# A change to a kernel

A Trainium2 kernel in raw Bass. Each change is traced through the code before it is run; then its result is given, and at the end why.

## The inputs

From the reference program:

~~~python
kernel_name = 'mk_adj_preln_d4_adj_512_2d96b9'
~~~

The reference program's inputs, by name, type and shape:

~~~text
x: float32 [3327, 512]
adj: int32 [3327, 3327]
L0_gnn_W_self: float32 [512, 512]
L0_gnn_b_self: float32 [512]
L0_gnn_W_nb: float32 [512, 512]
L0_gnn_b_nb: float32 [512]
L0_gnn_W_comb: float32 [1024, 512]
L0_gnn_b_comb: float32 [512]
L1_gnn_W: float32 [8, 512, 64]
L1_gnn_a: float32 [8, 128]
L2_gnn_W: float32 [4, 128, 128]
L2_gnn_a: float32 [4, 256]
L3_gnn_W: float32 [512, 512]
L3_gnn_a1: float32 [512]
L3_gnn_a2: float32 [512]
~~~

## The kernel

This version passes the check below. Parts that the changes do not touch are left out, as marked.

~~~python
import concourse.bass as bass
from concourse import mybir
from contextlib import ExitStack
N, D, P = 3327, 512, 128
NT = 26
LAST = N - (NT - 1) * P
NEG = -9000000000000000.0
HEADS = [1, 8, 4, 1]
FP32 = mybir.dt.float32
I32 = mybir.dt.int32
BF16 = mybir.dt.bfloat16
FP16 = mybir.dt.float16
U32 = mybir.dt.uint32
ALU = mybir.AluOpType
ACT = mybir.ActivationFunctionType
AX = mybir.AxisListType
NK = 16
LROW = 20
NSEG = 5
SEG = 666
PART = SEG + 8
HALF = 256
ROW = 2 * HALF + 8
WIDE = 2 * HALF + 16
LOW = -1e30
GUESS = float(0x5F3759DF - (1 << 30) - (1 << 22))
TILES_WITH = [26, 25, 21, 16, 11, 7, 4, 2, 1, 1, 1, 1, 1, 1, 1]
SLOTS = [sum(t < n for n in TILES_WITH) for t in range(NT)]
TOTAL = sum(SLOTS)
ORDER = [23, 24, 21, 22, 19, 20, 17, 18, 16, 25, 14, 15, 12, 13, 11, 9, 10, 7, 8, 5, 6, 4, 0, 1, 2, 3]
FIRST = [sum(SLOTS[t] for t in ORDER[:s]) for s in range(NT + 1)]
NS = 32
FIRST_XV = 14
NX = 5
PAIRS = {1: 0, 2: 0, 3: 0, 4: 1, 5: 2, 6: 2, 7: 3, 8: 3, 15: 6}
def units(l, t):
    pairs = PAIRS[SLOTS[t]] if l == 1 else 0
    return [(2 * k, 2) for k in range(pairs)] + [(k, 1) for k in range(2 * pairs, SLOTS[t])]
def aided(l, t):
    return {15: 4, 8: 2, 7: 2, 6: 1, 5: 1, 4: 1}.get(SLOTS[t], 0) if l == 2 else 0
def aided_ahead(l, s):
    return sum(aided(i, t) for i in range(1, l + 1) for t in (ORDER if i < l else ORDER[:s]))
def units_ahead(l, s):
    return sum(len(units(i, t)) for i in range(1, l + 1) for t in (ORDER if i < l else ORDER[:s]))
def halvings(n):
    steps = []
    while n > 1:
        steps.append((n, min(n // 2, 2)))
        n -= steps[-1][1]
    return steps
class Signals(dict):
    def __init__(self, nc, ctx, prefix):
        super().__init__()
        self.nc, self.ctx, self.prefix = nc, ctx, prefix
    def __missing__(self, name):
        self[name] = self.ctx.enter_context(self.nc.semaphore(self.prefix + name))
        return self[name]
class Steps:
    def __init__(self, e, sem):
        self.e, self.sem, self.n = e, sem, 0
    def __call__(self, instruction):
        instruction.then_inc(self.sem, 1)
        self.n += 1
    def wait(self):
        if self.n:
            self.e.wait_ge(self.sem, self.n)
def rows(t):
    return min(P, N - t * P)
def pieces(t):
    return [(0, P)] if t < NT - 1 else [(0, 112), (112, LAST)]
def places():
    base, before, held, at = {}, {}, [None] * NS, 0
    for l in range(4):
        for s, t in enumerate(ORDER):
            if at + SLOTS[t] > NS:
                at = 0
            base[l, s] = at
            for k in range(SLOTS[t]):
                before[l, s, k] = held[at]
                held[at] = (l, s, k)
                at += 1
    return base, before
def dense(nc, ctx, g, dr):
    f, WE, st, ident = g["f"], g["WE"], g["small"], g["ident"]
    S = Signals(nc, ctx, "n_")
    ps, ps2 = g["psum"][:, 0, :], g["psum"][:, 1, :]
    brow, ones = g["brow"], g["ones"]
    hT = f(0, 4 * N).rearrange("p (k n) -> p k n", n=N)
    WH = f(13312, NT * D).rearrange("p (t o) -> p t o", o=D)
    base = 13312 * 2
    DB, U = f(base, N), f(base + 3328, N)
    ADJ = f(base + 6656, N).bitcast(I32)
    V = f(base + 9984, N)
    PT = f(base + 13312, NT * P).rearrange("p (t i) -> p t i", i=P)
    WDB = f(base + 13312, 4 * P).rearrange("p (k i) -> p k i", i=P)
    assert base + 13312 + NT * P <= g["arena_words"]
    XT, YT, VT, H, HT, BI = (f(base + D * k, D) for k in range(6))
    W = f(base + 3328, 4 * D).rearrange("p (k o) -> p k o", k=4)
    W2 = f(base + 3328 + 4 * D, 4 * D).rearrange("p (k o) -> p k o", k=4)
    columns = [(j, min(D, N - j)) for j in range(0, N, D)]
    groups = [(c, [(j, min(P, N - j * P)) for j in range(c, min(c + 4, NT))]) for c in range(0, NT, 4)]
    def got(e, name):
        e.wait_ge(S[name], 1)
        e.sem_clear(S[name])
    def step(e, name, instruction):
        instruction.then_inc(S[name], 1)
        e.wait_ge(S[name], 1)
        e.sem_clear(S[name])
    def sync(e):
        def at(i):
            return bass.ds(nc.s_assert_within(i * P - ((i + 7) >> 5), 0, N - P, skip_runtime_bounds_check_because="i < 26"), P)
        def move(dst, src, **how):
            e.dma_start(dst, src, **how).then_inc(S["moved"], 16)
            e.wait_ge(S["moved"], 16)
            e.sem_clear(S["moved"])
        def add_rows(l, i):
            move(XT, (dr["x"] if l <= 1 else dr["XS"][l - 2])[at(i), :])
            if l:
                move(YT, dr["Y"][at(i), :])
            if l == 1:
                move(VT, dr["V"][at(i), :])
            e.sem_inc(S["vector_turn"], 1)
            if l:
                got(e, "sync_turn")
                move((dr["out"] if l == 4 else dr["XS"][l - 1])[at(i), :], XT)
                if l < 4:
                    e.sem_inc(S["vector_turn"], 1)
        for l in range(4):
            NH, F = HEADS[l], D // HEADS[l]
# ... lines 130 to 166 left out
    def tensor(e):
        def product(w, n):
            for k in range(4):
                last = e.matmul(ps[:, 0:n], HT[:, k * P:(k + 1) * P], w(k), start=k == 0, stop=k == 3)
            return last
        for l in range(4):
            NH, F = HEADS[l], D // HEADS[l]
# ... lines 174 to 206 left out
    def vector(e):
        def v(instruction):
            step(e, "v_step", instruction)
# ... lines 210 to 225 left out
        for l in range(4):
            NH, F = HEADS[l], D // HEADS[l]
# ... lines 228 to 249 left out
            for h in range(NH):
                if l:
                    got(e, "vector_turn")
                    e.tensor_copy(WDB, WE[:, l - 1, :, h:h + 1].broadcast_to([P, 4, P])).then_inc(S["tensor_turn"], 1)
                    for q, (j, n) in enumerate(columns):
                        got(e, "vector_turn")
                        after = "tensor_turn" if q < len(columns) - 1 else "sync_turn"
                        e.tensor_copy(DB[:, j:j + n], ps[:, 0:n]).then_inc(S[after], 1)
                with e.Fori(0, NT):
# ... lines 259 to 274 left out
                    for c, js in groups:
                        got(e, "vector_turn")
                        full = [j for j, n in js if n == P]
                        last = e.tensor_copy(PT[:, c:c + len(full), :], ps[:, 0:len(full) * P].rearrange("p (t i) -> p t i", i=P))
                        for j, n in js[len(full):]:
                            last = e.tensor_copy(PT[0:n, j, :], ps[0:n, (j - c) * P:(j - c + 1) * P])
                        last.then_inc(S["tensor_turn"], 1)
# ... lines 282 to 285 left out
    def scalar(e):
        for l in range(4):
            with e.Fori(0, NT):
                if l == 3:
                    got(e, "scalar_turn")
                    e.activation(VT, VT, ACT.Exp).then_inc(S["vector_turn"], 1)
                got(e, "scalar_turn")
                e.activation(H, XT, ACT.Relu, bias=st[:, 9:10], scale=st[:, 8:9]).then_inc(S["tensor_turn"], 1)
            for h in range(HEADS[l] if l else 0):
                with e.Fori(0, NT):
                    got(e, "scalar_turn")
                    e.activation(U, U, ACT.Exp, bias=st[:, 11:12], accum_out=st[:, 10:11]).then_inc(S["vector_turn"], 1)
    return dict(sync=sync, tensor=tensor, vector=vector, scalar=scalar)
def edges(nc, ctx, g, dr):
    f, psum = g["f"], g["psum"]
    ident, WE = g["ident"], g["WE"]
    S = Signals(nc, ctx, "s_")
    g["flag_set"] = S["flag"]
    at = [0]
    def take(n, shape=None, dt=None):
        v = f(at[0], n)
        at[0] += n
        if dt is not None:
            v = v.bitcast(dt)
        return v if shape is None else v.rearrange(shape[0], **shape[1])
    by_tile = lambda n: ("p (t c) -> p t c", dict(t=NT))
    X = take(NT * D, ("p (t o) -> p t o", dict(o=D)))
    WLF = [take(4 * WIDE) for _ in range(2)]
    W0 = [w[:, 0:4 * D].rearrange("p (k o) -> p k o", k=4) for w in WLF]
    WL = [w.rearrange("p (k a o) -> p k a o", k=4, a=2) for w in WLF]
    R = take(NT * LROW, by_tile(LROW))
    lists_at = at[0]
    LR = take(NT * LROW, by_tile(LROW))
    IDX, IDP, NID = take(NT * NK, by_tile(NK), U32), take(NT * NK, by_tile(NK), U32), take(NT, None, U32)
    EMPTY = take(NT * NK, by_tile(NK))
    assert at[0] - lists_at >= NSEG * PART // 2
    MARK = [f(lists_at, NSEG * PART // 2).bitcast(FP16)]
    SM = take(2 * NT * 8, ("p (a t h) -> p a t h", dict(a=2, h=8)))
    COUNT, FOUND, DEG, RDEG, CAP = (take(NT) for _ in range(5))
    HS = take(4 * NT, ("p (k t) -> p k t", dict(k=4)))
    B3, ones16 = take(HALF, None, BF16), take(P // 2, None, BF16)
    UPPER = take(P)
    NCL = NK + 1
    CLASS = take(NCL)
    KIND, AHEAD, ONES = take(NCL * NT), take(NCL * NT + 1), take(NCL * NT)
    RANK, RANK8 = take(NT), take(NT * 8, ("p (t c) -> p t c", dict(c=8)))
    RANKI, TILEI, TILEF, ADDR = take(NT, None, I32), take(NT, None, I32), take(NT), take(NT, None, U32)
    PICK, COLUMN, CAND2, tmp16 = take(NSEG * 8, None, U32), take(NSEG * 8), take(NSEG * 8), take(NK)
    START, EIGHT = take(NSEG), take(4, None, FP16)
    ST6, MV = take(NT * 6, ("p (t c) -> p t c", dict(c=6))), take(NT * 2, ("p (t c) -> p t c", dict(c=2)))
    RS, NM, HV, TT = take(NT), take(NT), take(NT), take(NT)
    hsum, mrow, fl, LONE = take(4), take(ROW), take(5), take(NT - 1)
    small = [take(20) for _ in range(2)]
    HH = [take(D) for _ in range(2)]
    H, SQ = HH
    HT = [take(D, ("p (k i) -> p k i", dict(k=4))) for _ in range(2)]
    WO = [take(WIDE) for _ in range(2)]
    ring = at[0]
    GB = take(NS * WIDE, ("p (n o) -> p n o", dict(o=WIDE)))
    after = at[0]
# ... lines 346 to 349 left out
    ADJ = [take(NSEG * SEG)]
    TO = [WO[0][:, 0:D], WO[1][:, 0:D], take(D), take(D)]
    PARTS = [v[0:1, 0:HALF].bitcast(BF16) for v in (KIND, AHEAD, take(HALF))]
    assert at[0] <= after
    at[0] = after
    AB = [f(after + D * n, D) for n in range(6)]
    ADJ = [take(NSEG * SEG), take(NSEG * SEG), ADJ[0]]
    assert at[0] <= g["arena_words"], at[0]
    at[0] = after
    XV = [take(2 * D) for _ in range(NX)]
    E = [take(NK * 8) for _ in range(2)]
    most, rden = take(16), take(16)
    ROWS = WO + [v[:, 0:WIDE] for v in XV[0:2]]
    Y = [take(D) for _ in range(2)]
# ... lines 364 to 368 left out
    p_num = [psum[:, 2, :], psum[:, 3, :], psum[:, 0, :]]
    p_wh, p_sc = [psum[:, b:b + 2, 0:HALF + 8] for b in (6, 4)], psum[:, 5, 0:16]
    first = [(1.7, ("turn", 0))] + [(3.5, ("mix", 0, k)) for k in range(4)] + [(3.5, ("bias", 0))]
    second = [(1.7, ("turn", 1))] + [(3.5, ("mix", 1, k)) for k in range(4)] + [(4.4, ("bias", 1))]
    own_work = [(1.95, ("own", t, part)) for t in range(NT) for part in range(2)]
    work = first + own_work[:8] + second + own_work[8:]
    total, spent = sum(w for w, _ in work), 0.0
    JOBS = [[] for _ in range(NT + 1)]
# ... lines 377 to 380 left out
    BANKS = [("turn", 0), ("mix", 0), ("turn", 1), ("mix", 1), ("turn", 3)]
    GROUPS = [(0, 5), (5, 13), (13, NT)]
    NORMS = {2: 0, 4: 1, 10: 2}
    BASE, BEFORE = places()
    SETS, SET_OF, at_set = {}, {}, 0
    for l in (1, 2, 3):
        s = 0
        while s < NT:
            t, n = ORDER[s], SLOTS[ORDER[s]]
            c = 2 if ORDER[s + 1:s + 2] == [t + 1] and SLOTS[t + 1] == n and BASE[l, s + 1] == BASE[l, s] + n else 1
            for i in range(c):
                SET_OF[l, s + i] = (at_set, i, c)
            SETS[at_set] = (l, s, c)
            at_set, s = at_set + 1, s + c
    XV_AFTER = [next(r for r in range(max(s, FIRST_XV), NT) if r == NT - 1
                     or NT * (FIRST[r + 1] - FIRST[FIRST_XV]) >= (s - 2) * (TOTAL - FIRST[FIRST_XV])) for s in range(NT)]
    STEP_OF_LAST = ORDER.index(NT - 1)
    SETUP = dict(ident=2, xpad=3, mark=9, eight=10, start=11, id=13, upper=15, mrow=20, ones=21, we=22, ones16=23, classes=24, line=25,
                 sm=26, cap=26 + len(set(SLOTS)))
    def bank(kind, which, k):
        return 4 * BANKS.index((kind, which)) + k
    def wait_pieces(e, name, t, n):
        e.wait_ge(S[name + "_0"], 16 * n)
        if t == NT - 1:
            e.wait_ge(S[name + "_1"], 16)
    def start_pieces(e, name, t, dst, src):
        for q, (a, b) in enumerate(pieces(t)):
            e.dma_start(dst(a, b), src(a, b)).then_inc(S[f"{name}_{q}"], 16)
    def wait_gather(e, l, s):
        e.wait_ge(S[f"gather{s % 8}"], 16 * (l * sum(SLOTS[t] for t in ORDER[s % 8::8]) + sum(SLOTS[t] for t in ORDER[s % 8:s + 1:8])))
    def wait_used(e, l, s, k):
        n = FIRST[s] + k + 1
        if l == 0:
            e.wait_ge(S["added"], adds_ahead(s + 1))
        elif l < 3:
            e.wait_ge(S["summed"], units_ahead(l, s) + max(i for i, (first, _) in enumerate(units(l, ORDER[s])) if first <= k) + 1)
        else:
            e.wait_ge(S["blended"], n)
    def adds_ahead(s):
        return sum(max(len(halvings(SLOTS[t])), 1) for t in ORDER[:s])
    def wait_num_read(e, l, s):
        if l < 3:
            e.wait_ge(S["x_new"], l * NT + s + 1)
        else:
            e.wait_ge(S["y"], s + 1)
    def ht_of(m, t):
        return HT[m % 2] if m >= NT else X[:, t, :].rearrange("p (k i) -> p k i", k=4)
    def wait_out(e, name, t):
        n, last = (4, NT - 1) if name == "tout" else (2, STEP_OF_LAST)
        e.wait_ge(S[f"{name}{t % n}_0"], 16 * (t // n + 1))
        if t == last:
            e.wait_ge(S[f"{name}{t % n}_1"], 16)
    def wait_products(e, m):
        if m < NT:
            e.wait_ge(S["own_self"], m + 1)
        else:
            e.wait_ge(S["proj"], m - NT + 1)
    def row_buffer(l, s):
        return WO[s % 2] if l == 0 else ROWS[s % 4]
    def wait_stored(e, l, s):
        e.wait_ge(S[f"stored{s % 4}"], 16 * (l * len(range(s % 4, NT, 4)) + s // 4 + 1))
        if s == STEP_OF_LAST:
            e.wait_ge(S["stored_end"], 16 * (l + 1))
    def halves(v):
        return v.rearrange("p (a o) -> p a o", a=2)
    def sync(e):
        def load_adj(t):
            if t >= 3:
                e.wait_ge(S["mark"], t - 2)
            if t == NT - 1:
                e.wait_ge(S["adjpad"], 1)
            buf = ADJ[t % 3].bitcast(I32)
            start_pieces(e, f"adj{t % 3}", t, lambda a, b: buf[a:b, 0:N], lambda a, b: dr["adj"][t * P + a:t * P + b, :])
        def load_x(k):
            a, b = GROUPS[k]
            b = min(b, NT - 1)
            e.dma_start(X[:, a:b, :], dr["x"][a * P:b * P, :].rearrange("(t p) o -> p t o", p=P)).then_inc(S[f"x{k}"], 16)
            if k == 2:
                e.wait_ge(S["setup"], SETUP["xpad"])
                t = NT - 1
                start_pieces(e, "xc", t, lambda a, b: X[a:b, t, :], lambda a, b: dr["x"][t * P + a:t * P + b, :])
        def wl(i):
            e.wait_ge(S[("own_nb", "own_self")[i]], NT)
            e.wait_ge(S[f"pw{i}"], 16)
            e.wait_ge(S[f"pw{i + 2}"], 16)
            src = dr["PW"][i + 2].rearrange("p (k a o) -> p k a o", k=4, a=2)
            for a in range(2):
                e.dma_start(WL[i][:, :, a, 0:HALF], src[:, :, a, :]).then_inc(S[f"wl{i}"], 16)
        e.dma_start(g["brow"][0:1, 1, :], dr["b_comb"].rearrange("(a n) -> a n", a=1)).then_inc(S["bcomb"], 16)
        load_adj(0)
# ... lines 471 to 488 left out
        for n in range(6):
            l, s = divmod(n, 2)
            l, NH = l + 1, HEADS[l + 1]
            F = D // NH
            if l < 3:
# ... lines 494 to 520 left out
        for l in range(4):
# ... lines 522 to 534 left out
            elif l == 2:
                e.wait_ge(S["hsum"], 3)
                e.dma_start(dr["T"][3][N, 0:D].rearrange("(k p) -> p k", p=P), hsum, allow_slow_non_contiguous=True).then_inc(S["mean_out"], 16)
                e.dma_start(dr["T"][3][N:N + 1, D:ROW], mrow[0:1, HALF:HALF + 8]).then_inc(S["mean_out"], 16)
        for k in range(5):
            e.wait_ge(S[f"pw{k}"], 16)
        e.wait_ge(S["pb_out"], 16)
        e.wait_ge(S["out"], 16 * NT)
    def tensor(e):
        def prep_bank(n, fn):
            if n >= 2:
                e.wait_ge(S["bank_out"], n - 1)
            for c in range(3):
                fn(p_prep[n % 2], c)
            fn(p_prep[n % 2], 3).then_inc(S["bank_in"], 1)
        def turn(which):
            src = PA
            e.wait_ge(S["w3" if which == 3 else f"pa{which}"], 16)
            e.wait_ge(S["setup"], SETUP["ident"])
            for k in range(4):
                prep_bank(bank("turn", which, k),
                          lambda to, c: e.transpose(to[:, c * P:(c + 1) * P], src[:, c, k * P:(k + 1) * P], ident))
        def mix(which, k):
            w = (PB, S2)[which]
            e.wait_ge(S["bank_out"], bank("turn", which, 3) + 1)
            e.wait_ge(S[f"pb{which}"], 16)
            prep_bank(bank("mix", which, k),
                      lambda to, c: e.matmul(to, S1[:, c, k * P:(k + 1) * P], w[:, c, :], start=c == 0, stop=c == 3))
        def bias(which):
            w = (PB, S2)[which]
            e.wait_ge(S[f"bcol{which}"], 16)
            e.wait_ge(S[f"pb{which}"], 16)
            for c in range(4):
                last = e.matmul(p_bias[0:1, :], g["bcol"][:, c:c + 1], w[:, c, :], start=which == 0 and c == 0, stop=False)
            last.then_inc(S["bias_mm"], 1)
            if which:
                e.wait_ge(S["bcomb"], 16)
                e.wait_ge(S["setup"], SETUP["ones"])
                e.matmul(p_bias[0:1, :], g["ones"][0:1, 0:1], g["brow"][0:1, 1, :], start=False, stop=True).then_inc(S["bias_sum"], 1)
        def turn_rows(src, n, m):
            to = p_rows[m % 2] if m < NT else p_t
            if m >= NT:
                e.wait_ge(S["ht"], 4 * m)
            elif m >= 2:
                e.wait_ge(S["ht"], 4 * (m - 1))
            for k in range(4):
                last = e.transpose(to[:, k * P:k * P + n], src[0:n, k * P:(k + 1) * P], ident[0:n, 0:n])
            last.then_inc(S["tr"], 1)
        def node_tr(t, m, src=None):
            e.wait_ge(S["h"], m + 1)
            turn_rows((HH[m % 2] if m < NT else H) if src is None else src, rows(t), m)
        def own(t, part):
            n = rows(t)
            if t == 0 and part == 0:
                node_tr(0, 0)
                node_tr(1, 1)
                e.wait_ge(S["bank_out"], bank("mix", 0, 3) + 1)
            if part == 0:
                e.wait_ge(S["ht"], 4 * (t + 1))
                if t >= 2:
                    e.wait_ge(S["own_row"], t - 1)
            for k in (2 * part, 2 * part + 1):
                last = e.matmul(p_own[t % 2][0:n, :], ht_of(t, t)[:, k, 0:n], W0[0][:, k, :], start=k == 0, stop=k == 3)
            if part:
                last.then_inc(S["own_nb"], 1)
            elif t + 2 < NT:
# ... lines 601 to 616 left out
        def do(job):
            if job[0] == "turn":
                turn(job[1])
            elif job[0] == "mix":
                mix(job[1], job[2])
            elif job[0] == "bias":
                bias(job[1])
            else:
                own(job[1], job[2])
# ... lines 626 to 652 left out
        def scores_of(s):
            t, m = ORDER[s], 3 * NT + s
            n = rows(t)
            e.wait_ge(S["scored_row"], m - NT)
            for k in range(4):
                e.wait_ge(S["ht"], 4 * m + k + 1)
                last = e.matmul(p_sc[0:n, :], HT[m % 2][:, k, 0:n], WE[:, 2, k, :], start=k == 0, stop=k == 3)
            last.then_inc(S["proj"], 1)
        def sums(l, s, n):
            i, of = l * NT + s, units(l, ORDER[s])
            if n == 0:
                if l == 1 and s < 3:
                    e.wait_ge(S["v_row"], NT)
                    e.wait_ge(S["own_row"], NT)
                else:
                    wait_num_read(e, *(divmod(i - 3, NT) if s >= 3 else (l - 1, NT - 1)))
            mine = len(of) - aided(l, ORDER[s])
            if n < mine:
                e.wait_ge(S["weighed"], units_ahead(l, s) - aided_ahead(l, s) + n + 1)
            else:
                e.wait_ge(S["aided"], aided_ahead(l, s) + n - mine + 1)
            e.matmul(p_num[s % 3].rearrange("p (a o) -> p a o", a=2), ident, halves(GB[:, BASE[l, s] + of[n][0], :])[:, :, 0:HALF],
                     start=n == 0, stop=n == len(of) - 1).then_inc(S["summed"], 1)
        def mean(l):
            e.wait_ge(S["hsum"], l + 1)
            for a in range(2):
                for k in range(4):
                    last = e.matmul(p_t[0:1, a * HALF:(a + 1) * HALF], hsum[:, k:k + 1], WL[l][:, k, a, 0:HALF], start=k == 0, stop=k == 3)
            last.then_inc(S["mean"], 1)
            e.wait_ge(S["mrow"], l + 1)
        node_tr(ORDER[0], NT)
        for s in range(NT):
            for k in range(4):
                products(0, s, k)
                if s + 1 < NT and k == 1:
                    node_tr(ORDER[s + 1], NT + s + 1)
        e.wait_ge(S["fl"], 1)
        e.matmul(p_small[:, 0:1], g["ones"], fl[:, 4:5], start=True, stop=True).then_inc(S["flag_mm"], 1)
        mean(0)
        for l in (1, 2):
            for r in range(1, NT + 4):
                if 0 <= r - 4 < NT and (l == 2 or r - 1 < NT + 1):
                    node_tr(ORDER[r - 4], (l + 1) * NT + r - 4, None if l == 1 else row_buffer(2, r - 4))
                n = len(units(l, ORDER[r - 1])) if r - 1 < NT else 0
                for k in range(max(n, 4)):
                    if k < n:
                        sums(l, r - 1, k)
                    if l == 1 and k < 4 and 0 <= r - 4 < NT:
                        products(l, r - 4, k)
                    if l == 1 and k == 1 and NT + 1 <= r < NT + 3:
                        node_tr(ORDER[r - 3], (l + 1) * NT + r - 3)
                if l == 2 and 0 <= r - 4 < NT:
                    scores_of(r - 4)
            if l == 1:
# ... lines 707 to 721 left out
    def scalar(e):
        def turn(which):
            if which == 1:
                e.wait_ge(S["bank_in"], bank("mix", 0, 3) + 1)
            if which == 3:
                e.wait_ge(S["bank_in"], bank("mix", 1, 3) + 1)
            for k in range(4):
                n = bank("turn", which, k)
                e.wait_ge(S["bank_in"], n + 1)
                e.activation(S1[:, k, :], p_prep[n % 2], ACT.Copy).then_inc(S["bank_out"], 1)
        def mix(which, k):
            n = bank("mix", which, k)
            e.wait_ge(S["bank_in"], n + 1)
            e.activation(W0[which][:, k, :], p_prep[n % 2], ACT.Copy).then_inc(S["bank_out"], 1)
        def bias(which):
            if which:
                e.wait_ge(S["bias_sum"], 1)
                e.activation(g["brow"][0:1, 0, :], p_bias[0:1, :], ACT.Copy).then_inc(S["bias_row"], 1)
        def node_h(to, t, m, scale, shift):
            n = rows(t)
            if m >= NT:
                e.wait_ge(S["tr"], m)
            elif m >= 2:
                e.wait_ge(S["tr"], m - 1)
            e.activation(to[0:n, 0:D], X[0:n, t, :], ACT.Relu, bias=shift[0:n, :], scale=scale[0:n, :]).then_inc(S["h"], 1)
        def first_h(t):
            e.wait_ge(S["ln0"], [a <= t < b for a, b in GROUPS].index(True) + 1)
            node_h(HH[t % 2], t, t, RS[:, t:t + 1], NM[:, t:t + 1])
        def node_ht(t, m, summed=True):
            n = rows(t)
            ht, src = ht_of(m, t), p_rows[m % 2] if m < NT else p_t
            e.wait_ge(S["tr"], m + 1)
            if m >= NT + 2:
                e.wait_ge(S["proj"], m - 2 - NT + 1)
            if not summed:
                e.activation(ht[:, :, 0:n], src.rearrange("p (k i) -> p k i", k=4)[:, :, 0:n], ACT.Copy).then_inc(S["ht"], 4)
                return
            for k in range(4):
                e.activation(ht[:, k, 0:n], p_t[:, k * P:k * P + n], ACT.Copy, accum_out=HS[:, k, t:t + 1]).then_inc(S["ht"], 1)
        def own(t, part):
            n = rows(t)
            if t == 0 and part == 0:
                first_h(0)
                first_h(1)
                node_ht(0, 0, False)
                first_h(2)
                node_ht(1, 1, False)
            if part == 0:
                if t + 2 < NT:
                    node_ht(t + 2, t + 2, False)
                if t + 3 < NT:
                    first_h(t + 3)
                return
            e.wait_ge(S["own_nb"], t + 1)
            if t >= 4:
                wait_out(e, "tout", t - 4)
            e.activation(TO[t % 4][0:n, :], p_own[t % 2][0:n, :], ACT.Copy).then_inc(S["own_row"], 1)
            e.wait_ge(S["own_row"], t + 1)
            start_pieces(e, f"tout{t % 4}", t, lambda a, b: dr["T"][0][t * P + a:t * P + b, 0:D], lambda a, b: TO[t % 4][a:b, :])
        def own_self(s):
            t = ORDER[s]
            n = rows(t)
            e.wait_ge(S["own_self"], s + 1)
            if s < 2:
                wait_out(e, "tout", NT - 2 + s)
            else:
                wait_out(e, "vout", s - 2)
            e.activation(WO[s % 2][0:n, 0:D], p_own[s % 2][0:n, :], ACT.Copy).then_inc(S["v_row"], 1)
            e.wait_ge(S["v_row"], s + 1)
            start_pieces(e, f"vout{s % 2}", t, lambda a, b: dr["XV"][t * P + a:t * P + b, 0:D], lambda a, b: WO[s % 2][a:b, 0:D])
        def mark(t):
            wait_pieces(e, f"adj{t % 3}", t, t // 3 + 1)
            if t >= 3:
                e.wait_ge(S["scan"], t - 2)
            else:
                e.wait_ge(S["setup"], SETUP["mark"])
            e.activation(MARK[t % 3].rearrange("p (s n) -> p s n", s=NSEG)[:, :, 0:SEG], ADJ[t % 3].bitcast(I32).rearrange("p (s n) -> p s n", s=NSEG),
                         ACT.Sign, accum_out=COUNT[:, t:t + 1]).then_inc(S["mark"], 1)
        mark(0)
        turn(0)
        mark(1)
        for k in range(2):
            mix(0, k)
        for t in range(NT + 1):
            if t + 2 < NT:
                mark(t + 2)
            for job in JOBS[t]:
                if job in (("turn", 0), ("mix", 0, 0), ("mix", 0, 1)):
                    continue
                if job[0] == "turn":
                    turn(job[1])
                elif job[0] == "mix":
                    mix(job[1], job[2])
                elif job[0] == "bias":
                    bias(job[1])
                else:
                    own(job[1], job[2])
        def exp(l, s):
            j, i, c = SET_OF[l, s]
            if i:
                return
            w = c * SLOTS[ORDER[s]] * HEADS[l]
            e.wait_ge(S["shifted"], j + 1)
            e.activation(E[j % 2][:, 0:w], E[j % 2][:, 0:w], ACT.Exp).then_inc(S["exp"], 1)
        def wait_row_free(l, s):
            if l == 0 and s < 2:
                wait_out(e, "vout", NT - 2 + s)
            elif l == 0:
                wait_stored(e, l, s - 2)
            elif s >= 4:
                wait_stored(e, l, s - 4)
            elif l == 2:
                wait_stored(e, l - 1, max(i for i in range(NT) if i % 4 == s))
            elif s < 2:
                wait_stored(e, 0, NT - 2 + s)
            else:
                e.wait_ge(S["x_new"], NT)
        def aid(s):
            j, i, c = SET_OF[2, s]
            t = ORDER[s]
            n, NH = SLOTS[t], HEADS[2]
            if aided(2, t):
                e.wait_ge(S["normalized"], j + 1)
            for k in range(n - aided(2, t), n):
                for h in range(NH):
                    part = halves(GB[:, BASE[2, s] + k, :])[:, h // 2, h % 2 * P:h % 2 * P + P]
                    last = e.activation(part, part, ACT.Copy, scale=E[j % 2][:, (i * n + k) * NH + h:(i * n + k) * NH + h + 1])
                last.then_inc(S["aided"], 1)
        def products_out(l, s):
            t = ORDER[s]
            n, buf = rows(t), row_buffer(l, s)
            wait_products(e, (l + 1) * NT + s)
            wait_row_free(l, s)
            e.activation(halves(buf)[0:n, :, :], p_wh[s % 2][0:n, :, :], ACT.Copy).then_inc(S["row"], 1)
            e.activation(SM[0:n, (l + 1) % 2, t, :], p_wh[s % 2][0:n, 1, HALF:HALF + 8], ACT.Copy).then_inc(S["scored_row"], 1)
        def scores_out(s):
            t = ORDER[s]
            n = rows(t)
            wait_products(e, 3 * NT + s)
            e.activation(SM[0:n, 1, t, :], p_sc[0:n, 8:16], ACT.Copy)
            e.activation(row_buffer(2, s)[0:n, D:ROW], p_sc[0:n, 0:8], ACT.Copy).then_inc(S["scored_row"], 1)
        def new_h(l, s):
            m = (l + 1) * NT + s
            e.wait_ge(S["ln"], l * NT + s + 1)
            if l == 2:
                wait_row_free(l, s)
            node_h(row_buffer(2, s) if l == 2 else H, ORDER[s], m, small[m % 2][:, 8:9], small[m % 2][:, 9:10])
        def squares(l, s):
            m = (l + 1) * NT + s
            e.wait_ge(S["centred"], (l - 1) * NT + s + 1)
            e.activation(SQ, X[:, ORDER[s], :], ACT.Square, bias=small[m % 2][:, 6:7], accum_out=small[m % 2][:, 7:8]).then_inc(S["squared"], 1)
        def elu(s):
            e.wait_ge(S["summed"], units_ahead(2, s + 1))
            if s >= 2:
                e.wait_ge(S["x_new"], 2 * NT + s - 1)
            e.activation(Y[s % 2], p_num[s % 3], ACT.Relu, scale=-1.0).then_inc(S["below"], 1)
            e.wait_ge(S["below"], s + 1)
            e.activation(Y[s % 2], Y[s % 2], ACT.Exp, scale=-1.0).then_inc(S["elu"], 1)
        def mean_row(l):
            e.wait_ge(S["mean"], l + 1)
            if l:
                e.wait_ge(S["mean_out"], 16)
            else:
                e.wait_ge(S["zero"], 4 * 16)
            for a in range(2):
                last = e.activation(mrow[0:1, a * (HALF + 8):a * (HALF + 8) + HALF], p_t[0:1, a * HALF:(a + 1) * HALF], ACT.Copy)
            last.then_inc(S["mrow"], 1)
        for s in range(NT):
            own_self(s)
        for l in range(2):
            e.wait_ge(S["own_self"], NT)
            e.wait_ge(S[f"pw{l}"], 16)
            e.wait_ge(S["reduced"], 2 * (l + 1))
            for a in range(2):
                last = e.activation(WL[l][:, :, a, HALF:HALF + 8], WE[:, l, :, 8 * a:8 * a + 8], ACT.Copy)
            last.then_inc(S["we"], 1)
        for r in range(1, NT + 4):
            if 0 <= r - 2 < NT:
                node_ht(ORDER[r - 2], NT + r - 2)
            if 0 <= r - 3 < NT:
                products_out(0, r - 3)
            if r - 1 < NT:
                new_h(0, r - 1)
        mean_row(0)
        for l in (1, 2):
            for r in range(NT + 6):
                if 0 <= r - 3 < NT:
                    squares(l, r - 3)
                if l == 2 and 0 <= r - 2 < NT:
                    elu(r - 2)
                if l == 1 and 0 <= r - 4 < NT:
                    node_ht(ORDER[r - 4], (l + 1) * NT + r - 4)
                if 0 <= r - 5 < NT:
                    if l == 1:
                        products_out(l, r - 5)
                    else:
                        scores_out(r - 5)
                if l == 2 and 0 <= r - 4 < NT:
                    node_ht(ORDER[r - 4], (l + 1) * NT + r - 4)
                if l == 2 and 0 <= r - 1 < NT:
                    aid(r - 1)
                if r < NT:
                    exp(l, r)
                if 0 <= r - 3 < NT:
                    new_h(l, r - 3)
            if l == 1:
                mean_row(1)
        for r in range(1, NT + 2):
            if r - 1 < NT:
                exp(3, r - 1)
            if 0 <= r - 2 < NT:
                node_ht(ORDER[r - 2], 4 * NT + r - 2, False)
    def gpsimd(e):
        setup = Steps(e, S["setup"])
        def memset(to, value):
            setup.wait()
            setup(e.memset(to, value))
        def identity_in(to, op):
            memset(to, 0.0 if op == ALU.not_equal else 1.0)
            fill, pattern, mult = (1.0, [[-1, P]], 1) if op == ALU.not_equal else (0.0, [[1, P]], -1)
            setup.wait()
            setup(e.affine_select(out=to, in_=to, compare_op=op, fill=fill, base=0, pattern=pattern, channel_multiplier=mult))
        def iota(to, pattern, base, mult):
            setup.wait()
            setup(e.iota(to, pattern=pattern, base=base, channel_multiplier=mult, allow_small_or_imprecise_dtypes=True))
        identity_in(ident, ALU.not_equal)
        memset(X[96:P, NT - 1, :], 0.0)
        for m in range(3):
            memset(MARK[m], 1.0)
            memset(ADJ[m][:, N:], 0.0)
        memset(EIGHT, 1.0)
        iota(START, [[SEG, NSEG]], 1, 0)
        memset(R.rearrange("p t c -> p (t c)"), 0.0)
        iota(R[:, :, 17], [[P, NT]], 0, 1)
        identity_in(UPPER, ALU.is_gt)
        memset(mrow, 0.0)
        memset(mrow[0:1, D:ROW], float(N))
        memset(mrow[32:33, D:ROW], float(N + 1))
        memset(mrow[64:65, HALF:HALF + 8], LOW)
        memset(mrow[96:97, D:ROW], LOW)
        memset(g["ones"], 1.0)
        memset(WE.rearrange("p l k h -> p (l k h)"), 0.0)
        memset(ones16, 1.0)
        iota(CLASS, [[-1, NCL]], NK, 0)
        memset(ONES, 1.0)
        memset(SM.rearrange("p a t h -> p (a t h)"), 0.0)
        for n in sorted(set(SLOTS), reverse=True):
            memset(CAP[:, SLOTS.index(n):], float(n))
        assert setup.n == SETUP["cap"]
        e.wait_ge(S["bank_in"], bank("turn", 0, 3) + 1)
        e.dma_start(PA, dr["W_self"].rearrange("(k p) o -> p k o", p=P)).then_inc(S["pa1"], 16)
        e.dma_start(S2, dr["W_comb"][0:D, :].rearrange("(k p) o -> p k o", p=P)).then_inc(S["pb1"], 16)
        e.wait_ge(S["bias_mm"], 1)
        e.dma_start(g["bcol"], dr["b_self"].rearrange("(k p) -> p k", p=P), allow_slow_non_contiguous=True).then_inc(S["bcol1"], 16)
        whole, left = g["brow"][0:1, 0, :], g["brow"][0:1, 1, :]
        split = Steps(e, S["bias_split"])
        e.wait_ge(S["bias_row"], 1)
        split(e.tensor_copy(PARTS[0], whole))
        split.wait()
        split(e.tensor_tensor(left, whole, PARTS[0], ALU.subtract))
        split.wait()
        split(e.tensor_copy(PARTS[1], left))
        split.wait()
        split(e.tensor_tensor(PARTS[2], left, PARTS[1], ALU.subtract))
        split.wait()
        for k in range(3):
            e.dma_start(B3[k:k + 1, :], PARTS[k]).then_inc(S["b3"], 16)
        raw = RAW2.rearrange("p (h o) -> p h o", h=4)
        e.dma_start(raw, dr["W2"].rearrange("h p o -> p h o")).then_inc(S["w2"], 16)
        e.wait_ge(S["bank_in"], bank("turn", 1, 3) + 1)
        e.dma_start(PA, dr["W3"].rearrange("(k p) o -> p k o", p=P)).then_inc(S["w3"], 16)
        e.wait_ge(S["w2"], 16)
        e.wait_ge(S["bank_out"], bank("mix", 0, 3) + 1)
        e.wait_ge(S["bias_mm"], 1)
        quarters = [[(0, 1), (1, -1), (2, -1), (3, -1)], [(1, 1), (0, 1), (3, -1), (2, 1)],
                    [(2, 1), (3, 1), (0, 1), (1, -1)], [(3, 1), (2, -1), (1, 1), (0, 1)]]
        ham = Steps(e, S["hamilton"])
        for q in range(4):
# ... lines 1000 to 1015 left out
        def rows_of(l, s):
            t = ORDER[s]
            if s >= 8:
                wait_used(e, l, s - 8, SLOTS[ORDER[s - 8]] - 1)
            for k in range(SLOTS[t]):
                old = BEFORE[l, s, k]
                if old is not None:
                    wait_used(e, *old)
                e.indirect_dma_start(GB[:, BASE[l, s] + k, 0:ROW], None, dr["T"][l],
                                     bass.IndirectOffsetOnAxis(ap=(IDP if l else IDX)[:, t, k:k + 1], axis=0)).then_inc(S[f"gather{s % 8}"], 16)
        e.wait_ge(S["scan"], NT)
# ... lines 1027 to 1045 left out
        for l in (1, 2, 3):
# ... lines 1047 to 1051 left out
            for s in range(NT + lag):
                if ORDER[s:s + 1] == [NT - 1]:
                    e.wait_ge(S["mean_out"], 16 * (l if l < 3 else 4))
                if s < NT:
                    rows_of(l, s)
                if l == 3 and s >= lag:
                    e.wait_ge(S["y"], s - lag + 1)
                    t = ORDER[s - lag]
                    e.indirect_dma_start(dr["out"], bass.IndirectOffsetOnAxis(ap=NID[:, t:t + 1], axis=0), X[:, t, :], None,
                                         bounds_check=N - 1, oob_is_err=False).then_inc(S["out"], 16)
    def vector(e):
# ... lines 1063 to 1116 left out
        def go(work, n=1):
            for _ in range(n):
                next(work, None)
# ... lines 1120 to 1202 left out
        for l in (1, 2, 3):
# ... lines 1204 to 1207 left out
            NH = HEADS[l]
# ... lines 1209 to 1249 left out
                e.tensor_scalar(st[:, 6:7], st[:, 0:1], -1.0 / D, None, ALU.mult).then_inc(S["centred"], 1)
                yield
                e.wait_ge(S["squared"], (l - 1) * NT + s + 1)
            else:
                ln(e.bn_stats(st[:, 0:6], x))
                yield
                ln.wait()
                ln(e.bn_aggr(st[:, 6:8], st[:, 0:6]))
                yield
            yield from rsqrt(ln, st[:, 8:9], st[:, 7:8], st[:, 13:14], st[:, 14:15], m - 1, 1.0 / D if l else 1.0)
            ln.wait()
            e.scalar_tensor_tensor(st[:, 9:10], st[:, 6:7], 1.0 if l else -1.0, st[:, 8:9], ALU.mult, ALU.mult).then_inc(S["ln"], 1)
            yield
        def mean_h(l):
            e.wait_ge(S["ht"], 4 * (l + 2) * NT)
            if l:
                e.wait_ge(S["mean"], l)
            place(e.tensor_reduce(hsum, HS, AX.X, ALU.add))
            place.wait()
            e.tensor_scalar(hsum, hsum, 1.0 / N, None, ALU.mult).then_inc(S["hsum"], 1)
        def own_added(s):
            t, xv = ORDER[s], XV[s % NX]
            e.wait_ge(S[f"xv{s % NX}"], 16 * (s // NX + 1))
            e.wait_ge(S["added"], adds_ahead(s + 1))
            own(e.scalar_tensor_tensor(X[:, t, :], X[:, t, :], RDEG[:, t:t + 1], xv[:, 0:D], ALU.mult, ALU.add))
            yield
            own.wait()
            e.scalar_tensor_tensor(X[:, t, :], X[:, t, :], 0.0, xv[:, D:2 * D], ALU.max, ALU.add).then_inc(S["x_new"], 1)
            yield
        own = Steps(e, S["own_step"])
        for r in range(NT + 1):
            finished = [s for s in range(NT) if XV_AFTER[s] == r - 1]
            nrm = (step for s in finished for step in norm(0, s))
            for s in finished:
                fin = own_added(s)
                go(fin)
                if s > finished[0]:
                    go(nrm, 3)
                go(fin)
            go(nrm)
            if r < NT:
                t, base = ORDER[r], BASE[0, r]
                wait_gather(e, 0, r)
                e.tensor_copy(IDP[:, t, 0:SLOTS[t]], GB[:, base:base + SLOTS[t], D]).then_inc(S["moved"], 1)
                go(nrm)
                e.wait_ge(S["own_self"], r + 1)
                if SLOTS[t] == 1:
                    added(e.tensor_copy(X[:, t, :], GB[:, base, 0:D]))
                made = [0] * SLOTS[t]
                for n, c in halvings(SLOTS[t]):
                    ready = max(made[n - 2 * c:n])
                    if ready:
                        e.wait_ge(S["added"], ready)
                    into, rest = GB[:, base + n - 2 * c:base + n - c, 0:D], GB[:, base + n - c:base + n, 0:D]
                    added(e.tensor_tensor(X[:, t:t + 1, :] if n == 2 else into, into, rest, ALU.add))
                    made[n - 2 * c:n - c] = [added.n] * c
                    go(nrm, 3 * len(finished))
            go(nrm, 36)
        mean_h(0)
        e.wait_ge(S["flag_mm"], 1)
        e.tensor_scalar(g["flag"], p_small[:, 0:1], 0.5, None, ALU.is_gt).then_inc(S["flag"], 1)
        def weights_of(l, s):
            j, i, c = SET_OF[l, s]
            n, NH = SLOTS[ORDER[s]], HEADS[l]
            return j, i, c, n, NH, E[j % 2][:, 0:c * n * NH].rearrange("p (c k h) -> p c k h", c=c, h=NH)
        def shifted(l, s):
            t = ORDER[s]
            j, i, c, n, NH, u = weights_of(l, s)
            if i:
                return
            at = HALF if l < 3 else D
            d = GB[:, BASE[l, s]:BASE[l, s] + c * n, at:at + NH].rearrange("p (c k) h -> p c k h", c=c)
            top = most[:, 0:c * NH].rearrange("p (c h) -> p c h", c=c)
            for q in range(c):
                wait_gather(e, l, s + q)
            if s == 0:
                e.wait_ge(S["scored_row"], l * NT)
            if l >= 2:
                before, first, steps = SETS[j - 2]
                e.wait_ge(S["aided"], aided_ahead(before, first + steps))
            if l == 3 and SETS[j - 2][0] == 3:
                e.wait_ge(S["blended"], FIRST[SETS[j - 2][1] + SETS[j - 2][2]])
            soft(e.tensor_tensor(u, d, SM[:, l % 2, t:t + c, 0:NH].unsqueeze(2).broadcast_to([P, c, n, NH]), ALU.add))
            yield
            soft.wait()
            soft(e.scalar_tensor_tensor(u, u, 0.2, u, ALU.mult, ALU.max))
            yield
            soft.wait()
            soft(e.tensor_reduce(top, u.rearrange("p c k h -> p c h k"), AX.X, ALU.max))
            yield
            soft.wait()
            e.tensor_tensor(u, u, top.unsqueeze(2).broadcast_to([P, c, n, NH]), ALU.subtract).then_inc(S["shifted"], 1)
            yield
        def normalized(l, s):
            j, i, c, n, NH, u = weights_of(l, s)
            if i:
                return
            den = rden[:, 0:c * NH].rearrange("p (c h) -> p c h", c=c)
            e.wait_ge(S["exp"], j + 1)
            soft(e.tensor_reduce(den, u.rearrange("p c k h -> p c h k"), AX.X, ALU.add))
            yield
            soft.wait()
            soft(e.reciprocal(rden[:, 0:c * NH], rden[:, 0:c * NH]))
            yield
            soft.wait()
            e.tensor_tensor(u, u, den.unsqueeze(2).broadcast_to([P, c, n, NH]), ALU.mult).then_inc(S["normalized"], 1)
            yield
        pair = Steps(e, S["pair_step"])
        def weigh(l, s):
            j, i, _, n, NH, us = weights_of(l, s)
            u = us[:, i]
            def row(k):
                return halves(GB[:, BASE[l, s] + k, :])[:, :, 0:HALF]
            def weighed(k):
                both = row(k).rearrange("p a (h o) -> p a h o", o=D // NH)
                p = u[:, k, :].rearrange("p (a h) -> p a h", a=2).unsqueeze(3).broadcast_to([P, 2, NH // 2, D // NH])
                e.wait_ge(S["normalized"], j + 1)
                return e.tensor_tensor(both, both, p, ALU.mult)
            for k, size in units(l, ORDER[s])[:n - aided(l, ORDER[s])]:
                if size == 1:
                    weighed(k).then_inc(S["weighed"], 1)
                    yield
                else:
                    pair(weighed(k))
                    yield
                    pair(weighed(k + 1))
                    yield
                    pair.wait()
                    e.tensor_tensor(row(k), row(k), row(k + 1), ALU.add).then_inc(S["weighed"], 1)
                    yield
        def finish(l, s):
            x, num, total = X[:, ORDER[s], :], p_num[s % 3], small[((l + 1) * NT + s) % 2][:, 0:1]
            e.wait_ge(S["summed"], units_ahead(l, s + 1))
            if s >= 2:
                e.wait_ge(S["centred"], (l - 1) * NT + s - 1)
            elif l == 2:
                e.wait_ge(S["centred"], NT - 1 + s)
            if l == 1:
                e.scalar_tensor_tensor(x, num, 1.0, x, ALU.mult, ALU.add, accum_out=total).then_inc(S["x_new"], 1)
                yield
                return
            e.wait_ge(S["below"], s + 1)
            soft(e.scalar_tensor_tensor(x, num, 0.0, x, ALU.max, ALU.add))
            yield
            soft.wait()
            e.wait_ge(S["elu"], s + 1)
            e.scalar_tensor_tensor(x, Y[s % 2], -1.0, x, ALU.add, ALU.add, accum_out=total).then_inc(S["x_new"], 1)
            yield
        for l in (1, 2):
            for r in range(NT + 3):
                fin = finish(l, r - 3) if r >= 3 else none
                nrm = norm(l, r - 3) if r >= 3 else none
                sh = shifted(l, r) if r < NT else none
                on = 0 <= r - 1 < NT
                nz = normalized(l, r - 1) if on else none
                go(fin)
                go(nz)
                go(fin)
                go(nz)
                go(nrm)
                go(nz)
                for k, _ in enumerate(weigh(l, r - 1) if on else none):
                    if k:
                        go(nrm, 2)
                        go(sh)
                for _ in range(12):
                    go(nrm)
                    go(sh)
            mean_h(l)
        for r in range(NT + 4):
            sh = shifted(3, r) if r < NT else none
            nz = normalized(3, r - 1) if 0 <= r - 1 < NT else none
            go(nz)
            go(sh)
            go(nz)
            go(sh)
            go(nz)
            if 0 <= r - 1 < NT:
                s = r - 1
                j, i, _, n, NH, us = weights_of(3, s)
                u = us[:, i]
                y, base = Y[s % 2], BASE[3, s]
                e.wait_ge(S["normalized"], j + 1)
                if s >= 2:
                    e.wait_ge(S["tr"], 4 * NT + s - 1)
                else:
                    e.wait_ge(S["x_new"], 3 * NT)
                for k in range(n):
                    if k:
                        blend.wait()
                        blend(e.scalar_tensor_tensor(y, GB[:, base + k, 0:D], u[:, k, :], y, ALU.mult, ALU.add))
                    else:
                        blend(e.tensor_scalar(y, GB[:, base, 0:D], u[:, 0, :], None, ALU.mult))
                    go(sh)
            if 0 <= r - 3 < NT:
                s = r - 3
# ... lines 1446 to 1451 left out
_W = {"W_self": "L0_gnn_W_self", "b_self": "L0_gnn_b_self", "W_nb": "L0_gnn_W_nb", "b_nb": "L0_gnn_b_nb",
      "W_comb": "L0_gnn_W_comb", "b_comb": "L0_gnn_b_comb", "W1": "L1_gnn_W", "a1": "L1_gnn_a",
      "W2": "L2_gnn_W", "a2": "L2_gnn_a", "W3": "L3_gnn_W", "a30": "L3_gnn_a1", "a31": "L3_gnn_a2"}
def program(nc, ins, out):
    dr = {k: ins[v] for k, v in _W.items()}
    dr.update(x=ins["x"], adj=ins["adj"], out=out)
    with ExitStack() as ctx:
        def scratch(name, shape):
            return nc.dram_tensor(name, shape, FP32, kind="Internal").ap()
# ... lines 1461 to 1472 left out
        arena = ctx.enter_context(nc.sbuf_tensor("arena", [P, words], FP32))
        misc = ctx.enter_context(nc.sbuf_tensor("misc", [P, 1536], FP32))
        flag = ctx.enter_context(nc.sbuf_tensor("flag", [P, 1], I32))
        psum = ctx.enter_context(nc.psum_tensor("psum", [P, 8, D], FP32))
        def f(o, n):
            return arena[:, o:o + n]
# ... lines 1479 to 1484 left out
        all_out = ctx.enter_context(nc.semaphore("all_out"))
        def both(name):
            def emit(e):
                sparse[name](e)
                if name == "sync":
                    e.sem_inc(all_out, 1)
                e.wait_ge(g["flag_set"], 1)
                full = e.value_load(g["flag"][0:1, 0:1], min_val=0, max_val=1)
                with e.If(full == 1):
                    e.wait_ge(all_out, 1)
                    general[name](e)
            return emit
# ... lines 1497 to 1502 left out
_INS = ["x", "adj", *_W.values()]
def kernel(**inputs):
# ... lines 1505 to 1510 left out
    for name in _INS:
        a = _np.ascontiguousarray(inputs[name])
        arrays[f"in_{name}"] = a
        args[name] = nc.dram_tensor(f"in_{name}", a.shape, _mybir.dt.from_np(a.dtype), kind="ExternalInput").ap()
    out = nc.dram_tensor("out_0", (N, D), _mybir.dt.float32, kind="ExternalOutput").ap()
# ... lines 1516 to 1519 left out
~~~

## The check

Each version is built for the chip and then run in the instruction-level simulator with its race detector on. The run must end, and the outputs must be finite and agree with the reference within bounds. A version can fail by a data race, a semaphore race, a deadlock, NaN or inf, wrong values, a read of memory that it has not written, or a refusal by the build. The simulator fills memory that was never written with NaN and refuses most reads of bytes that still belong to an earlier tile.

## Change 1, to the kernel above

~~~diff
--- before.py
+++ after.py
@@ -32,12 +32,12 @@
 NS = 32
 FIRST_XV = 14
 NX = 5
-PAIRS = {1: 0, 2: 0, 3: 0, 4: 1, 5: 2, 6: 2, 7: 3, 8: 3, 15: 6}
+PAIRS = {1: 0, 2: 1, 3: 1, 4: 1, 5: 2, 6: 2, 7: 3, 8: 3, 15: 6}
 def units(l, t):
     pairs = PAIRS[SLOTS[t]] if l == 1 else 0
     return [(2 * k, 2) for k in range(pairs)] + [(k, 1) for k in range(2 * pairs, SLOTS[t])]
 def aided(l, t):
-    return {15: 4, 8: 2, 7: 2, 6: 1, 5: 1, 4: 1}.get(SLOTS[t], 0) if l == 2 else 0
+    return ({15: 3, 8: 2, 7: 1, 6: 1, 5: 1, 4: 1} if l == 1 else {15: 4, 8: 2, 7: 2, 6: 1, 5: 1, 4: 1}).get(SLOTS[t], 0)
 def aided_ahead(l, s):
     return sum(aided(i, t) for i in range(1, l + 1) for t in (ORDER if i < l else ORDER[:s]))
 def units_ahead(l, s):
@@ -836,15 +836,16 @@
                 wait_stored(e, 0, NT - 2 + s)
             else:
                 e.wait_ge(S["x_new"], NT)
-        def aid(s):
-            j, i, c = SET_OF[2, s]
+        def aid(l, s):
+            j, i, c = SET_OF[l, s]
             t = ORDER[s]
-            n, NH = SLOTS[t], HEADS[2]
-            if aided(2, t):
+            n, NH = SLOTS[t], HEADS[l]
+            F = D // NH
+            if aided(l, t):
                 e.wait_ge(S["normalized"], j + 1)
-            for k in range(n - aided(2, t), n):
+            for k in range(n - aided(l, t), n):
                 for h in range(NH):
-                    part = halves(GB[:, BASE[2, s] + k, :])[:, h // 2, h % 2 * P:h % 2 * P + P]
+                    part = halves(GB[:, BASE[l, s] + k, :])[:, h * F // HALF, h * F % HALF:h * F % HALF + F]
                     last = e.activation(part, part, ACT.Copy, scale=E[j % 2][:, (i * n + k) * NH + h:(i * n + k) * NH + h + 1])
                 last.then_inc(S["aided"], 1)
         def products_out(l, s):
@@ -918,8 +919,8 @@
                         scores_out(r - 5)
                 if l == 2 and 0 <= r - 4 < NT:
                     node_ht(ORDER[r - 4], (l + 1) * NT + r - 4)
-                if l == 2 and 0 <= r - 1 < NT:
-                    aid(r - 1)
+                if 0 <= r - 1 < NT:
+                    aid(l, r - 1)
                 if r < NT:
                     exp(l, r)
                 if 0 <= r - 3 < NT:
@@ -1324,7 +1325,7 @@
                 wait_gather(e, l, s + q)
             if s == 0:
                 e.wait_ge(S["scored_row"], l * NT)
-            if l >= 2:
+            if j >= 2:
                 before, first, steps = SETS[j - 2]
                 e.wait_ge(S["aided"], aided_ahead(before, first + steps))
             if l == 3 and SETS[j - 2][0] == 3:
@@ -1365,7 +1366,8 @@
                 p = u[:, k, :].rearrange("p (a h) -> p a h", a=2).unsqueeze(3).broadcast_to([P, 2, NH // 2, D // NH])
                 e.wait_ge(S["normalized"], j + 1)
                 return e.tensor_tensor(both, both, p, ALU.mult)
-            for k, size in units(l, ORDER[s])[:n - aided(l, ORDER[s])]:
+            of = units(l, ORDER[s])
+            for k, size in of[:len(of) - aided(l, ORDER[s])]:
                 if size == 1:
                     weighed(k).then_inc(S["weighed"], 1)
                     yield
~~~

### Trace

1. The diff, in order.
   - `PAIRS`: 2-slot and 3-slot tiles get one pair at l=1, which changes the counts behind `weighed`, `summed` and `pair_step`.
   - `aided`: nonzero at l=1 (15:3, 8:2, 7:1, 6:1, 5:1, 4:1), which touches semaphore `aided`, `GB` and `E`.
   - `aid(l, s)`: general head width F, slices of `GB`, scale column of `E[j % 2]`.
   - Scalar loop: `aid(l, r - 1)` also runs in layer 1, before `exp(l, r)`.
   - `shifted`: the wait on `aided` now starts at `j >= 2`.
   - `weigh`: the unit list is sliced by `len(of) - aided`.

2. Do the aided units fall only on single slots? `units(1, t)` gives:
   - 15: pairs over 0..11, singles 12, 13, 14; aided 12..14.
   - 8: pairs over 0..5, singles 6, 7; both aided.
   - 7: single 6, aided.
   - 6: singles 4, 5; 5 aided.
   - 5: single 4, aided.
   - 4: singles 2, 3; 3 aided.
   - 3: pair 0..1, single 2, none aided. 2: one pair. 1: one single.
   `aid` walks `range(n - aided(l, t), n)`, exactly the tail singles, so no row is scaled twice or missed.

3. Do the counts agree between engines? First trips at l=1: t=23 has 2 slots and one unit. `weigh` issues two `pair(...)` products, `pair.wait()`, then the add with `weighed` +1. Tensor waits `weighed` >= 0-0+0+1 = 1 and issues one matmul with `start` and `stop` both true. Steps 0..3 give 4 units. Steps 4..8 have 3 slots and 2 units each, total 14; step 9 makes 15. Step 10 (t=14, 4 slots) has 3 units and `mine` 2: waits are `weighed` 16 and 17, then `aided` >= 0+2-2+1 = 1. Vector posts 16 and 17 there; scalar posts aided 1. Step 11 has units_ahead 18 and aided_ahead 1, so it wants `weighed` 18. Last, step 25 (7 slots): 4 units, 3 weighed, 1 aided. Layer total aided: 5+4+3+3+2+2 = 19. `aided_ahead(2, 0)` is 19, which layer 2 starts from. `finish`, `elu` and `wait_used` use `units_ahead`, the same function, so the smaller totals move together.

4. Are the operands in `aid` right at l=1? NH=8, F=64: h=3 gives half 0, columns 192..255; h=4 gives half 1, columns 0..63; h=7 gives half 1, columns 192..255. Each half is 264 wide and `weighed` covers columns 0:256 with heads split `(a h)`, the same mapping. At l=2, F=128 gives `h // 2` and `h % 2 * P`, unchanged. The scale column `(i * n + k) * NH + h` matches the `(c k h)` layout of u. Maximum for 15 slots is 14*8+7 = 119; for c=2, n=6, 95; E has 128. ScalarE takes scale as a [128,1] pointer in SBUF and evaluates in fp32, so the operand form is legal. Column 256..263, the score read by `shifted`, is not written.

5. Does `aid` see finished data? It waits `normalized` >= j+1. Vector posts that after `exp` and after `wait_gather` for every step of the set, so E and the gathered rows precede it. Vector weighs other rows k of the same step, disjoint from the aided ones. Eight activations per row are followed by one increment on the last; the Trainium skill gives ScalarE's queue as strict FIFO, and the completion increment rides on the producing engine instruction itself. Tensor reads the row only after its `aided` value.

6. Can E be overwritten while `aid` reads it? `shifted` for set j writes E[j%2]. The previous reader is set j-2. The wait is `aided_ahead(before, first + steps)`, covering both steps when c=2. Sets 0 and 1 have no earlier set. Middle trip: steps 10 and 11 (t=14, 15) form one set if contiguous. In layer 1, step 9 ends at slot 31, step 10 takes 0..3 and step 11 4..7, so c=2; the set two later starts at step 14 at the earliest and must see `aided` 2. Entering layer 2, step 24's set is j-2 and the wait is `aided_ahead(1, 25)` = 18. The old condition `l >= 2` is contained in `j >= 2`. Ordered.

7. Can the ring deliver new rows over ones still used? `wait_used` takes the highest unit whose `first <= k`. For k=1 of a 2-slot tile it is unit 0, whose matmul follows the add that read row 1. For aided row 14 it is unit index 8, the last. A gather therefore waits past both scaling and matmul.

8. Deadlock: does the earlier place of `aid` close a cycle? Scalar iteration r runs squares(r-3), node_ht(r-4), products_out(r-5), aid(r-1), exp(r), new_h(r-3). `node_ht(r-4)` needs the transpose at the head of tensor iteration r, hence sums(r-2) finished, hence aid(r-2), which scalar issued in iteration r-1. `products_out(r-5)` needs tensor iteration r-1, the same. `aid(r-1)` needs normalized(r-1) in vector iteration r, which needs exp(r-1) from scalar iteration r-1 and finish(r-3), whose sums need aid(r-3). Vector's `shifted(r)` needs at most aid(r-2), from scalar iteration r-1, ahead of anything vector has yet to issue. No back edge.

9. Gather against this chain, the tight end: layer 1 places step 22 at slots 0..14, step 23 at 15..22, step 24 at 23..29, step 25 at 0..6. Step 23 overwrites rows of steps 19..21; `shifted(23)` is in vector iteration 23 and weigh(21) was in iteration 22. Step 25 needs rows 0..6 of step 22, summed after vector iteration 23. The set of steps 19 and 20 needs slots 16..21, held by steps 14 and 15. All are at least two steps back.

10. Do the shortened `weigh` loops starve `nrm` or `sh`? Yields at l=1: 15 slots 18, 8 slots 9, 4 slots 4, 3 slots 4, 2 slots 3, 1 slot 1. The shortest case, one slot, is unchanged at 13 calls of `go(nrm)` and 12 of `go(sh)`. Every other case has more, and `shifted` needs 4. The body of `rsqrt` is left out, but the minimum has not dropped.

11. Tail: aid(1, 25) is issued at r=26 of a loop to NT+5, before `mean_row(1)`. Tensor's `max(n, 4)` keeps four product trips when n is 1 or 2. Both semaphores used already exist, each `aided` and `weighed` increment comes from one engine, and neither is cleared. Left-out lines of sync, tensor and gpsimd are not judged.

12. No fault found. The riskiest new access is scalar's read of E in layer 1 against the next `shifted` write; `if j >= 2:` with the wait on `aided_ahead(before, first + steps)` closes it. The forecast is that the version runs to the end with matching values.

Verdict before the run: it passes the check (chance of passing: 91 in 100).

### Result

The version deadlocked.

~~~text
DeadlockException: Deadlock detected!
simulate(): machine quiescent with 6 timeline(s) still parked — deadlock:
  The program has branches, so an instruction said to be still to come may never run.
  Core 0: DVE is stuck at I-9980 (EventSemaphore, just before kernel.py:1333): s_aided (Sem179) is 41 and must be >= 43. Everything found on this core that adds to it has run; ACT I-13731 (Activation, kernel.py:849) is the last in program order.
  Core 0: PE is stuck at I-4018 (EventSemaphore, just before kernel.py:581): s_blended (Sem180) is 36 and must be >= 40. DVE I-9986 (TensorScalarPtr, kernel.py:1444) would add 1, but comes 4 instructions after I-9980, where DVE is stuck; 82 more instructions would add to it.
  Core 0: PL is stuck at I-16222 (RegisterMove, just before kernel.py:1025): s_blended (Sem180) is 36 and must be >= 37. DVE I-9986 (TensorScalarPtr, kernel.py:1444) would add 1, but comes 4 instructions after I-9980, where DVE is stuck; 82 more instructions would add to it.
  Core 0: ACT is stuck at I-13839 (Activation, kernel.py:825): s_shifted (Sem210) is 42 and must be >= 43. DVE I-9992 (TensorTensor, kernel.py:1342) would add 1, but comes 7 instructions after I-9980, where DVE is stuck; 8 more instructions would add to it.
  Core 0: SP is stuck at I-334 (EventSemaphore, just before kernel.py:1494): s_out (Sem153) is 176 and must be >= 416. PL I-16239 (DMACopy, kernel.py:1061) would add 16, but comes 9 instructions after I-16222, where PL is stuck; 14 more instructions would add to it.
~~~

## Trying a fix

DVE waits in `shifted` for `s_aided` >= 43, but every increment found has run, leaving 41. `aid` is called only for layers 1 and 2. `TILES_WITH` gives them 3+2+2+3+4+5 = 19 and 4+2+4+3+4+5 = 22, together 41. The change dropped `if l == 2 else 0`, so its new `else` dictionary also serves l=3. There, once the set of steps 10 and 11 (t=14, 15, four slots each) is set j-2, `aided_ahead(3, 12)` adds 1+1 and asks for 43. That happens at step 14, before step 13 is blended: hence `s_blended` 36, which is FIRST[13]. ACT lacks `s_shifted` 43, PE and PL lack `s_blended`, and SP lacks `s_out`. A repair can make layer 3 count none. `aided` is the place, since all wait totals come from it.

~~~diff
--- before.py
+++ after.py
@@ -38,5 +38,5 @@
     return [(2 * k, 2) for k in range(pairs)] + [(k, 1) for k in range(2 * pairs, SLOTS[t])]
 def aided(l, t):
-    return ({15: 3, 8: 2, 7: 1, 6: 1, 5: 1, 4: 1} if l == 1 else {15: 4, 8: 2, 7: 2, 6: 1, 5: 1, 4: 1}).get(SLOTS[t], 0)
+    return ({15: 3, 8: 2, 7: 1, 6: 1, 5: 1, 4: 1} if l == 1 else {15: 4, 8: 2, 7: 2, 6: 1, 5: 1, 4: 1} if l == 2 else {}).get(SLOTS[t], 0)
 def aided_ahead(l, s):
     return sum(aided(i, t) for i in range(1, l + 1) for t in (ORDER if i < l else ORDER[:s]))
~~~

Layer 3 waits on `aided` now stop at 41, the total ScalarE posts, while layers 1 and 2 keep their shares of 19 and 22. Reuse of `E` inside layer 3 stays guarded by `blended`. No semaphore, space or instruction is added. The run already passed through layers 1 and 2, so the remaining risk is a value fault or a race that the deadlock hid, which looks small. Chance of passing: 94 in 100.

The patched version passed the check.

The run confirms that ending layer 3's share at zero cures the deadlock, and that no race or value fault lay hidden behind it. It does not show the chip's behaviour, since the patched version was not run on one. No order is added, and the pairs and the ScalarE aid of layer 1 stay as the change set them. The printed lines show no other place to mend.

## Why change 1 failed

The rule that decides the case comes from the code: the target of a wait for at least a count must not exceed the increments that are ever issued. Before the change `if l == 2 else 0` kept that true in layer 3, where `shifted` still waits on `aided` but no instruction adds to it. A chip would hang too (not run); the Trainium skill's page on debugging hangs lists unsatisfiable semaphore waits as a cause.

The trace in hindsight. The forecast was wrong. Step 1 recorded the `aided` hunk only as "nonzero at l=1" and missed that its `else` also covers l=3. Step 6 then checked the wait in layer 1 and on entry to layer 2, but not in layer 3. Step 8 reasoned that "`shifted(r)` needs at most aid(r-2)", although no `aid` exists in layer 3. Evaluating `aided(3, 14)` gives 1 where 0 is needed; the printed sum over `range(1, l + 1)`, `shifted(3, r)` and scalar's last loop suffice to show the fault. Step 11 visited the tail and `mean_row(1)` but not that last loop.

Smaller slips: in step 6 layer 1's step 9 occupies slot 30, not 31, and in step 9 the set of steps 19 and 20 takes slots 10..21, held before by steps 12 to 15, not only 16..21. The counts in step 3, including the layer 1 total of 19, recount correctly.

To carry over. When a count function that feeds semaphore targets has its layer condition rewritten, evaluate it for every layer its callers pass, here l=3 as well, and compare the largest target with the increments actually issued.
